# A change to a kernel

A Trainium2 kernel in raw Bass. Each change is traced through the code before it is run; then its result is given, and at the end why.

## The inputs

From the reference program:

~~~python
kernel_name = 'mk_flamingo_gated_d2_seqx_r8_5a8bd6'
~~~

The reference program's inputs, by name, type and shape:

~~~text
x: float32 [2, 512, 128]
ctx_512: float32 [2, 77, 64]
g_xattn: float32 [2]
g_ffn: float32 [2]
L0_xattn_Wq: float32 [128, 1024]
L0_xattn_Wk: float32 [64, 1024]
L0_xattn_Wv: float32 [64, 1024]
L0_xattn_Wo: float32 [1024, 128]
L0_xattn_bo: float32 [128]
L0_ffn_w_gate: float32 [512, 128]
L0_ffn_w_up: float32 [512, 128]
L0_ffn_w_down: float32 [128, 512]
L1_xattn_ln1_g: float32 [128]
L1_xattn_ln1_b: float32 [128]
L1_xattn_ln2_g: float32 [128]
L1_xattn_ln2_b: float32 [128]
L1_xattn_a1_wq: float32 [16, 128, 32]
L1_xattn_a1_wk: float32 [16, 128, 32]
L1_xattn_a1_wv: float32 [16, 128, 32]
L1_xattn_a1_li1_w: float32 [512, 128]
L1_xattn_a1_li1_b: float32 [128]
L1_xattn_a1_lnx_g: float32 [128]
L1_xattn_a1_lnx_b: float32 [128]
L1_xattn_a1_lny_g: float32 [128]
L1_xattn_a1_lny_b: float32 [128]
L1_xattn_a1_ln3_g: float32 [128]
L1_xattn_a1_ln3_b: float32 [128]
L1_xattn_a1_li2_w: float32 [128, 512]
L1_xattn_a1_li2_b: float32 [512]
L1_xattn_a1_li3_w: float32 [512, 128]
L1_xattn_a1_li3_b: float32 [128]
L1_xattn_a2_wq: float32 [16, 128, 32]
L1_xattn_a2_wk: float32 [16, 64, 32]
L1_xattn_a2_wv: float32 [16, 64, 32]
L1_xattn_a2_li1_w: float32 [512, 128]
L1_xattn_a2_li1_b: float32 [128]
L1_xattn_a2_lnx_g: float32 [128]
L1_xattn_a2_lnx_b: float32 [128]
L1_xattn_a2_lny_g: float32 [64]
L1_xattn_a2_lny_b: float32 [64]
L1_xattn_a2_ln3_g: float32 [128]
L1_xattn_a2_ln3_b: float32 [128]
L1_xattn_a2_li2_w: float32 [128, 512]
L1_xattn_a2_li2_b: float32 [512]
L1_xattn_a2_li3_w: float32 [512, 128]
L1_xattn_a2_li3_b: float32 [128]
L1_ffn_Wr: float32 [8, 128]
L1_ffn_W1: float32 [8, 128, 512]
L1_ffn_b1: float32 [8, 512]
L1_ffn_W2: float32 [8, 512, 128]
L1_ffn_b2: float32 [8, 128]
~~~

## The kernel

This version passes the check below. Parts that the changes do not touch are left out, as marked.

~~~python
from contextlib import ExitStack
import numpy as np
import concourse.bass as bass
import concourse.mybir as mybir
from concourse.alu_op_type import AluOpType as ALU
F32 = mybir.dt.float32
F32R = mybir.dt.float32r
BF16 = mybir.dt.bfloat16
ACT = mybir.ActivationFunctionType
AX = mybir.AxisListType
P = 128
NB = 2
NT = 4
TOK = NT * P
# ... lines 15 to 22 left out
D1 = 32
HG = P // D1
NG = H // HG
NGRP = NG * NB
# ... lines 27 to 43 left out
LN_ORDER = [("x", 0), ("x", 1), ("f0", 0), ("f0", 1), ("ln1", 0), ("a1", 0), ("ln1", 1), ("a1", 1),
# ... lines 45 to 49 left out
def build(nc, x, ctx_in, w64, w128, wf0, wa1, wa2, wa2kv, wf1, rows, cols, out):
    with ExitStack() as st:
        def sb(name, shape, dt=F32):
            return st.enter_context(nc.sbuf_tensor(name, shape, dt))
        def sem(name):
            return st.enter_context(nc.semaphore(name))
# ... lines 56 to 60 left out
        sides = sb("sides", [P, 4, 2, TOK])
        xo, xb = (sides[:, w, :, :].rearrange("p b (t n) -> p b t n", t=NT) for w in (2, 3))
# ... lines 63 to 78 left out
        heads_kv = {"l0": context_heads(at_PTc, H * D0 // P), "a2": context_heads(at_PTc, H * D1 // P)}
# ... lines 80 to 105 left out
        all_sides = [side.bitcast(F32R) for side in (first_sides, sides[:, :, :, :], third_sides, sides[:, :, :, :])]
        stack = sb("stack", [P, HG, 2, 2, TOK], F32R)
# ... lines 108 to 130 left out
        rd1 = sb("rd1", [P, HG, NT])
        rdx = xn[:, 0, :, :].rearrange("p t (h d) -> p t h d", d=D1)
# ... lines 133 to 135 left out
        ps = st.enter_context(nc.psum_tensor("ps", [P, 8, TOK], F32))
        BANKS = {"S0": 0, "S1": 1, "S2": 2, "S3": 3, "T0": 4, "T1": 5, "A": 6, "B": 7}
        def bank(res):
            return ps[:, BANKS[res], :]
# ... lines 140 to 159 left out
        proj_ready = sem("proj_ready")
        fold_dve, fold_act = sem("fold_dve"), sem("fold_act")
        vo_dve, vo_act = sem("vo_dve"), sem("vo_act")
        pads_zero = sem("pads_zero")
        nmax_ready, exp_done, pn_ready = sem("nmax_ready"), sem("exp_done"), sem("pn_ready")
        rden_ready = sem("rden_ready")
        ptc_dve, pvc_done = sem("ptc_dve"), sem("pvc_done")
        wsum_ready, ws_ready, wq_ready = sem("wsum_ready"), sem("ws_ready"), sem("wq_ready")
        xq_ready, xqT_ready = sem("xq_ready"), sem("xqT_ready")
        dg_ready, silu_ready = sem("dg_ready"), sem("silu_ready")
        xscale_ready, xround_ready = sem("xscale_ready"), sem("xround_ready")
        hscale_ready, hround_ready = sem("hscale_ready"), sem("hround_ready")
        hq_ready, hqT_ready = sem("hq_ready"), sem("hqT_ready")
# ... lines 173 to 180 stand in the diff
        rd1_ready, rdx_ready = sem("rd1_ready"), sem("rdx_ready")
        RT_ready, OT_ready = sem("RT_ready"), sem("OT_ready")
        gelu_done = sem("gelu_done")
        logits_ready, lexp_done = sem("logits_ready"), sem("lexp_done")
        out_ready, stored = sem("out_ready"), sem("stored")
        block = st.enter_context(nc.Block())
        fulls, frees = {k: 0 for k in BANKS}, {k: 0 for k in BANKS}
        last = {}
        where, filled_when, read_when = {}, {}, {}
        def claim(pe, res, key, read_by=None, filled_by=None):
            if res in last:
                pe.wait_ge(*last[res])
            if read_by is None:
# ... lines 194 to 199 left out
        def filled(ins, key):
            return ins.then_inc(filled_when[key][0], 1)
        def await_bank(eng, key):
            eng.wait_ge(*filled_when[key])
            return where[key]
        def release(ins, key):
            return ins.then_inc(read_when[key][0], 1)
        def nth(site, b):
            return LN_ORDER.index((site, b)) + 1
        def nthT(site, b):
            return LN_TRANSPOSED.index((site, b)) + 1
        def col(name, k=0, n=P):
            return cols_sb[0:n, COL_AT[name] + k:COL_AT[name] + k + 1]
        def row(name):
            n = ROWS.index(name) * P
# ... lines 215 to 217 left out
        def out_bank(site, b):
            return "AB"[(b + (site == "li1")) % 2]
        FOLD = {
            "l0": dict(d=D0, wk=wk0, wv=wv0, wq=lambda k: wqT0[:, k, :], wo=lambda k: wo0[:, k, :],
                       scale=float(D0) ** -0.5),
            "a2": dict(d=D1, wk=wa2kv_sb[:, 0, :], wv=wa2kv_sb[:, 1, :],
                       wq=lambda k: wa2_sb[:, 0, k * P:(k + 1) * P],
                       wo=lambda k: wa2_sb[:, 1, k * P:(k + 1) * P], scale=float(D1) ** -0.5),
# ... lines 226 to 256 left out
        VO_BANKS = {"l0": ("A", "B", "T0"), "a2": ("T0", "T1", "S2")}
        LATE_VO = {"l0": 5, "a2": 7}
        def await_folded_heads(eng, site, kv, ks):
# ... lines 260 to 262 left out
            for n, (f_ks, h) in enumerate(fold_uses(site)):
                if any(k * per + h in heads_of for k in f_ks):
                    _, copied, count = fold_copies[site, kv, n]
# ... lines 266 to 268 left out
        def await_copies(eng, copies, site, part):
            for copier in ("dve", "act"):
                done = [c[1:] for k, c in copies.items() if k[:2] == (site, part) and c[0] == copier]
                if done:
                    eng.wait_ge(*done[-1])
        def proj_before(site, kv):
            first = kv == 0 if site == "l0" else kv == 1
            return sum(2 * n_proj[s] for s in CROSS[:CROSS.index(site)]) + (0 if first else n_proj[site])
        FFN_W = {
            "a1f": (wa1_sb[:, 4, :], wa1_sb[:, 5, :], "a1_li2_b"),
            "a2f": (wa2_sb[:, 2, :], wa2_sb[:, 3, :], "a2_li2_b"),
            "f1": (wf1_sb[:, 0:HID], wf1_sb[:, HID:2 * HID], "f1_b1"),
        }
        NU = NB * NT * 2
        def unit(i):
            return i // 8, i // 2 % 4, i % 2
        PIECES = [[(0, 0), (0, 1), (0, 2), (0, 3)], [(1, 1), (1, 2), (1, 3)], [(2, 2), (2, 3), (3, 3)]]
        NHB = NB * H
        def head(n):
            t, j, e = n // (2 * HG), n % (2 * HG) // 2, n % 2
            return t // 2, j, e, HG * (2 * (t % 2) + e) + j
# ... lines 290 to 300 stand in the diff
                    eng.wait_ge(stacked[j], stack_count(1, j))
        def stack_count(t, j):
            return 16 * 4 * (t if j == 0 else t + 1)
        def value_tile(n):
            return NT + n // 4 - 2 if n % 4 == 0 and 8 <= n <= 20 else None
        def pt_base(n):
            return PT_PITCH * (n % PT_SLOTS)
        def pt_piece(n, piece):
            at_block = pt_base(n) + 3 * piece
            return PT[:, at_block:at_block + (12 if piece == 0 else 9), :]\
                .rearrange("p (j s) n -> p j s n", s=3)[:, :, piece, :]
        def pt_copier(n, piece):
            if piece == 0:
# ... lines 314 to 318 left out
        def _(pe):
            def transposes(key, res, src, n, width=P, parts=P):
                for t in range(n):
                    m = pe.transpose(bank(res)[0:width, t * parts:(t + 1) * parts], src(t), ident[0:parts, 0:parts])
                filled(m, key)
            def ln_transposes(site, b):
                res = "AB"[b]
                claim(pe, res, ("ln", site, b), read_by=(ynT_ready, b + 1) if site == "a1" else
                      (xnT_ready, nthT(site, b)))
                pe.wait_ge(xn_ready, nth(site, b))
                transposes(("ln", site, b), res, lambda t: xn[:, b, t, :], NT)
            def ctx_transposes(name, src, res):
# ... lines 331 to 333 left out
                filled(m, name)
            def project_context(site, kv):
                w = FOLD[site]["wv" if kv else "wk"]
                src = ctxT if site == "l0" else ctxnT
                for n, ks in enumerate(proj_groups(site)):
                    res = f"{'S' if site == 'l0' else 'T'}{n % 2}"
# ... lines 340 to 345 left out
                    filled(m, ("proj", site, kv, n))
            def fold(site, kv, pair_issued=None):
                f, src = FOLD[site], heads_kv[site][kv]
                wx = f["wo" if kv else "wq"]
                banks = ("T0", "T1", "A", "B") if site == "l0" else ("T0", "T1", "S0", "S1")
                uses = fold_uses(site)
                for n in range(0, len(uses), 2):
# ... lines 353 to 357 left out
                    for i, k in enumerate(ks):
                        for m in both:
# ... lines 360 to 362 left out
                            if i == len(ks) - 1:
                                filled(ins, ("fold", site, kv, m))
                    if pair_issued:
                        pair_issued(n // 2)
            def transpose_values(site, b, n, res):
                ks = VO_GROUPS[n]
                await_folded_heads(pe, site, 1, ks)
                pe.wait_ge(pads_zero, (4 + PC_SLOTS) * (CROSS.index(site) + 1))
# ... lines 371 to 373 left out
            def gate_up(n):
# ... lines 375 to 377 left out
                for q in range(2):
                    res = f"S{2 * (n % 2) + q}"
                    claim(pe, res, ("gu", n, q), read_by=None if q else (silu_ready, n + 1))
                    filled(pe.matmul(bank(res), xqT[:, b, t * P:(t + 1) * P], wf0b[:, q, :], start=True, stop=True),
                           ("gu", n, q))
            def xq_transposes(b):
                pe.wait_ge(xq_ready, b + 1)
                res = ("A", "T0")[b]
# ... lines 386 to 388 left out
                filled(m, ("xq", b))
            def cross(site):
                s = CROSS.index(site)
# ... lines 392 to 394 left out
                for i in range(NU + 3):
                    if i < NU:
# ... lines 397 to 399 left out
                        for q in range(2):
                            res = f"S{2 * (i % 2) + q}"
# ... lines 402 to 406 left out
                            filled(m, ("sc", site, i, q))
# ... lines 408 to 413 left out
                    if i >= 3:
# ... lines 415 to 425 left out
                        filled(m, ("out", site, b))
                    if 2 <= i < NU + 2:
                        j = i - 2
                        for res, chunks in (("T1", (0, 1, 2)), ("T0", (3, 4))):
                            claim(pe, res, ("pt", site, j, res),
                                  read_by=(ptc_dve, 2 * (s * NU + j) + 1 + (res == "T0")))
                            if res == "T1":
# ... lines 433 to 436 left out
                    if site == "a2" and i == 6:
                        ln_transposes("a2", 1)
                    if site == "a2" and i == NU:
                        ln_transposes("a2f", 0)
                    if 0 <= i - LATE_VO[site] < len(VO_GROUPS):
                        transpose_values(site, 1, i - LATE_VO[site], "B")
# ... lines 443 to 446 left out
                    if site == "l0" and i == 8:
                        pe.wait_ge(ctxn_ready, 1)
                        ctx_transposes("ctxnT", ctxn, "B")
                    if site == "l0" and i == 4:
                        pe.wait_ge(wsum_ready, 1)
                        claim(pe, "B", "wsum")
                        filled(pe.matmul(bank("B")[:, 0:3], ones[:, :], wsum[:, :], start=True, stop=True), "wsum")
            def ffn(site, b):
                w1, w2, _ = FFN_W[site]
                pe.wait_ge(xnT_ready, nthT(site, b))
                for k in range(NF):
                    res = f"S{k}"
                    claim(pe, res, ("up", site, b, k),
                          read_by=(gelu_done, FFNS.index(site) * NB + b + 1) if k == NF - 1 else None)
                    filled(pe.matmul(bank(res), w1[:, k * P:(k + 1) * P], xnT[:, b, :], start=True, stop=True),
                           ("up", site, b, k))
                if site == "f1":
                    claim(pe, "T0", ("logits", b), read_by=(logits_ready, b + 1))
                    for t in range(NT):
                        m = pe.matmul(bank("T0")[:, t * 8:(t + 1) * 8], xnT[:, b, t * P:(t + 1) * P],
                                      wf1_sb[:, 2 * HID:2 * HID + 8], start=True, stop=True)
                    filled(m, ("logits", b))
            def ffn_down(site, b, tiles=range(NT)):
                w2 = FFN_W[site][1]
                res = out_bank(site, b)
                if tiles[0] == 0:
                    pe.wait_ge(gelu_done, FFNS.index(site) * NB + b + 1)
# ... lines 474 to 478 left out
                if tiles[-1] == NT - 1:
                    filled(m, ("out", site, b))
            pe.wait_ge(pool_consts, 5)
            pe.wait_ge(loaded["ctx"], 16)
            ctx_transposes("ctxT", ctx_sb, "T0")
# ... lines 484 to 488 left out
            ln_transposes("x", 0)
            ln_transposes("x", 1)
            cross("l0")
            gate_up(1)
            for n in range(NB * NT + 4):
                if 1 <= n < NB * NT - 1:
                    gate_up(n + 1)
                if n >= 4:
# ... lines 497 to 505 left out
                    filled(m, ("out", "f0", b))
                if 3 <= n < NB * NT + 3:
                    j = n - 3
                    pe.wait_ge(hq_ready, j + 1)
                    claim(pe, f"T{j % 2}", ("hq", j), read_by=(hqT_ready, j + 1))
                    for k in range(NF):
                        m = pe.transpose(bank16(f"T{j % 2}")[:, k * P:(k + 1) * P],
                                         hqb[:, j % 2, k * P:(k + 1) * P], identb[:, :])
                    filled(m, ("hq", j))
                if n == 2:
                    xq_transposes(1)
            pe.wait_ge(loaded["wa1"], 16)
            def project(m, res):
                which, e, t = projection(m)
                b, g = t // 2, 2 * (t % 2) + e
                if which == "q":
                    pe.wait_ge(xnT_ready, nthT("a1", b))
                else:
                    pe.wait_ge(ynT_ready, b + 1)
                w, src = (wa1_sb[:, 0, :], xnT) if which == "q" else (wa1_sb[:, 1, :], ynT)
                claim(pe, res, ("qk", m), read_by=(lo_ready, m + 1))
                filled(pe.matmul(bank(res), w[:, g * P:(g + 1) * P], src[:, b, :], start=True, stop=True), ("qk", m))
# ... lines 528 to 539 stand in the diff
            def next_T():
                turn[0] += 1
                return f"T{turn[0] % 2}"
            def p_transposes(n, piece):
                res = next_T()
                blocks = PIECES[piece]
                pe.wait_ge(masked, NT * n + max(i for i, _ in blocks) + 1)
                claim(pe, res, ("p1", n, piece), read_by=pt_copier(n, piece))
                transposes(("p1", n, piece), res,
                           lambda q: pring[:, n % 2, blocks[q][0], blocks[q][1] * P:(blocks[q][1] + 1) * P],
                           len(blocks))
            def values(k, key_blocks):
                b = k // NG
                if NT - 1 in key_blocks:
# ... lines 554 to 556 left out
                    n1 = HG * (k + 1)
                    pe.wait_ge(pt_act, n1 + n1 // 2)
                    pe.wait_ge(pt_dve, n1 + n1 // 2)
                    claim(pe, "A", ("o1", k), read_by=(OT_ready, k + 1), filled_by=(pv1_done, k + 1))
                def weighted(jb, h, c0, c1, at_block, start, stop):
                    n = HG * k + h
                    d0 = head(n)[3] * D1
                    return pe.matmul(bank("A")[h * D1:(h + 1) * D1, c0 * P:c1 * P], V[:, b * NT + jb, d0:d0 + D1],
                                     PT[:, pt_base(n) + at_block:pt_base(n) + at_block + c1 - c0, :]
                                     .rearrange("p i n -> p (i n)"), start=start, stop=stop)
                for jb in key_blocks:
                    for h in range(HG):
                        weighted(jb, h, 0, min(jb + 1, NT - 1), 3 * jb, jb == NT - 1, jb == 0)
                if 0 in key_blocks:
                    for h in range(HG):
                        m = weighted(NT - 1, h, NT - 1, NT, 14, True, True)
# ... lines 573 to 579 stand in the diff
                pe.wait_ge(ynT_ready, t // NT + 1)
                claim(pe, res, ("v", t), read_by=((V_act, V_dve)[t % 2], t // 2 + 1))
                filled(pe.matmul(bank(res), ynT[:, t // NT, t % NT * P:(t % NT + 1) * P], wa1_sb[:, 2, :],
                                 start=True, stop=True), ("v", t))
# ... lines 584 to 591 stand in the diff
                claim(pe, res, ("out", "li1", b))
                for t in range(NT):
                    for g in range(NG):
                        m = pe.matmul(bank(res)[:, t * P:(t + 1) * P], hid[:, b, g, t * P:(t + 1) * P],
                                      wa1_sb[:, 3, g * P:(g + 1) * P], start=(g == 0), stop=(g == NG - 1))
                filled(m, ("out", "li1", b))
            for n in range(NHB + 2):
                k = n // HG - 1
                if n < NHB:
                    scores(n, 0)
                    scores(n, 1)
                if 1 <= n <= NHB:
                    p_transposes(n - 1, 0)
# ... lines 605 to 617 stand in the diff
                    sums_transposes(k)
                if n >= HG and n % HG == 2:
                    values(k, (3,))
                if n >= HG and n < NHB and n % HG == 3:
                    values(k, (1, 0))
                if n == NHB + 1:
# ... lines 624 to 630 stand in the diff
                if n == NHB:
                    li1(0)
            pe.wait_ge(ctxT_ready, 2)
            project_context("a2", 1)
            li1(1)
            ln_transposes("a1f", 0)
            project_context("a2", 0)
            pe.wait_ge(loaded["wa2"], 16)
            tiles_with_pair = {1: range(0, 1), 2: range(1, 2), 3: range(2, NT)}
            def down_beside_fold(b):
                def pair_issued(n):
                    if n in tiles_with_pair:
                        ffn_down("a1f", b, tiles_with_pair[n])
                return pair_issued
            ffn("a1f", 0)
            ln_transposes("a1f", 1)
# ... lines 647 to 651 left out
            ln_transposes("a2", 0)
            cross("a2")
            ffn("a2f", 0)
            ln_transposes("a2f", 1)
# ... lines 656 to 659 left out
            ln_transposes("f1", 0)
            ffn("f1", 0)
            ln_transposes("f1", 1)
            ffn("f1", 1)
            ffn_down("f1", 0)
            ffn_down("f1", 1)
        @block.sync
        def _(sp):
            sp.dma_start(ctx_sb[:, :, :], ctx_in).then_inc(loaded["ctx"], 16)
            sp.dma_start(wk0, w64[:, 0:H * D0]).then_inc(loaded["wk"], 16)
            sp.dma_start(wv0, w64[:, H * D0:2 * H * D0]).then_inc(loaded["wv"], 16)
            sp.dma_start(early[:, 0:1024], w128[:, 0:H * D0]).then_inc(loaded["wq"], 16)
            sp.dma_start(r[:, :, :, :], x).then_inc(loaded["x"], 16)
            sp.dma_start(early[:, 1024:2048], w128[:, H * D0:2 * H * D0]).then_inc(loaded["wo"], 16)
            sp.dma_start(rows_sb[:, :], rows.to_broadcast([P, NROW])).then_inc(loaded["rows"], 16)
            sp.dma_start(cols_sb[:, :], cols).then_inc(loaded["cols"], 16)
# ... lines 676 to 694 stand in the diff
            sp.dma_start(wf1_sb, wf1).then_inc(loaded["wf1"], 16)
            for b in range(NB):
                sp.wait_ge(out_ready, b + 1)
                sp.dma_start(out[:, b, :, :], xo[:, b, :, :]).then_inc(stored, 16)
            sp.wait_ge(stored, 16 * NB)
        @block.gpsimd
        def _(pool):
            pool.memset(ident[:, :], 0.0).then_inc(pool_step, 1)
            pool.memset(ones[:, :], 1.0).then_inc(pool_consts, 1)
            pool.memset(minus_half[:, :], -0.5).then_inc(pool_consts, 1)
            pool.wait_ge(pool_step, 1)
            pool.affine_select(out=ident[:, :], in_=ident[:, :], compare_op=ALU.not_equal, fill=1.0, base=0,
                               pattern=[[-1, P]], channel_multiplier=1).then_inc(pool_consts, 1)
# ... lines 708 to 717 left out
            def ternary(q, k):
                tmp = wq_f[:, q % 2, :]
                if k == 0:
# ... lines 721 to 723 left out
                    pool.tensor_scalar(tmp, wf0_sb[:, q, :], winv[:, q:q + 1], MAGIC, ALU.mult, ALU.add)\
# ... lines 725 to 728 left out
            def output_bias(j):
                if j == 0:
                    pool.wait_ge(loaded["rows"], 16)
                    pool.wait_ge(gates_ready, 1)
                    pool.tensor_scalar(bo_tg[:, :], row("bo"), tg[:, 0:1], None, ALU.mult).then_inc(bo_scaled, 1)
# ... lines 734 to 746 left out
            def cross(site):
                s = CROSS.index(site)
                for j in range(NU):
                    pool.wait_ge(rden_ready, s * NU + j + 1)
                    pv = Pc[:, j % PC_SLOTS, :].rearrange("p (h s) -> p h s", s=HS)[:, :, 0:M]
                    pool.tensor_tensor(pv, pv, rden[:, j % 4, :].unsqueeze(2).to_broadcast([P, 8, M]),
                                       ALU.mult).then_inc(pn_ready, 1)
# ... lines 754 to 769 left out
            for j in range(NB * NT):
                pool.wait_ge(hround_ready, j + 1)
                if j >= 2:
                    await_bank(pool, ("hq", j - 2))
# ... lines 774 to 776 left out
            power("a1", batches=[0])
            power("ln1", batches=[1])
            for n in range(NHB):
# ... lines 780 to 784 left out
                if n % HG == HG - 1:
                    k = n // HG
# ... lines 787 to 789 left out
                    pool.tensor_copy(rdx[:, :, :, :], rd1[:, :, :].rearrange("p h t -> p t h").unsqueeze(3)
                                     .to_broadcast([P, NT, HG, D1])).then_inc(rdx_ready, 1)
                if n == 0:
                    power("a1", batches=[1])
            power("a1f", batches=[0])
            power("a1f", batches=[1])
            pool.wait_ge(pv1_done, NGRP)
# ... lines 797 to 803 left out
        def _(act):
# ... lines 805 to 814 left out
            def ln_evac(site, b, names=None, dst=None, last=True):
                key = ("ln", site, b)
                res = await_bank(act, key)
# ... lines 818 to 827 left out
            def project_context(site, kv):
                if site == "a2":
                    act.wait_ge(pv1_done, NGRP - 1)
                for n, ks in enumerate(proj_groups(site)):
                    key = ("proj", site, kv, n)
                    res = await_bank(act, key)
# ... lines 834 to 836 left out
            def fold(site, kv):
                f = FOLD[site]
                for n, (ks, h) in enumerate(fold_uses(site)):
                    if fold_copies[site, kv, n][0] == "act":
                        key = ("fold", site, kv, n)
                        dst, src = folded(site, kv, ks, h, bank(await_bank(act, key)))
                        release(act.activation(dst, src, ACT.Copy, scale=f["scale"] if kv == 0 else 1.0), key)
            def copy_transposed_values(site, b):
                for n, ks in enumerate(VO_GROUPS):
                    if vo_copies[site, b, n][0] == "act":
                        key = ("vo", site, b, n)
                        res = await_bank(act, key)
# ... lines 849 to 860 left out
            def xq_evac(b):
                await_bank(act, ("xq", b))
                release(act.activation(xqT[:, b, :], bank16(where["xq", b])[:, 0:TOK], ACT.Copy), ("xq", b))
            def cross(site):
                s = CROSS.index(site)
                act.wait_ge(pads_zero, (4 + PC_SLOTS) * (s + 1))
                for i in range(NU + 1):
# ... lines 868 to 879 left out
                    if site == "l0" and i == 8:
                        act.wait_ge(loaded["cols"], 16)
                        res = await_bank(act, "ctxnT")
# ... lines 883 to 891 left out
            def gelu(site, b, names=None):
                for k in range(NF):
# ... lines 894 to 896 left out
                    res = await_bank(act, key)
                    release(act.activation(hid[:, b, k, :], bank(res), ACT.Gelu, bias=col(FFN_W[site][2], k)), key)
            await_bank(act, "ctxT")
            release(act.activation(ctxT[:, :], bank("T0")[0:CD, 0:NB * M], ACT.Copy), "ctxT")
# ... lines 901 to 908 left out
            def silu(n):
                b, t = n // NT, n % NT
                act.wait_ge(dg_ready, b + 1)
                res = await_bank(act, ("gu", n, 0))
# ... lines 913 to 921 left out
            for n in range(NB * NT + 3):
# ... lines 923 to 927 left out
                if n >= 3:
# ... lines 929 to 931 left out
                    res = await_bank(act, ("hq", j))
# ... lines 933 to 940 left out
            def high_half(m):
                which, e, t = projection(m)
                halves_free(act, m)
                res = await_bank(act, ("qk", m))
                act.activation(part(which + "h", t)[:, e, :], bank(res), ACT.Copy,
                               scale=float(D1) ** -0.5 if which == "q" else 1.0).then_inc(hi_ready, 1)
            def sums_across(k):
                if k:
                    act.wait_ge(OT_ready, k)
                res = await_bank(act, ("rt", k))
                release(act.activation(RT[:, :], bank(res), ACT.Copy), ("rt", k))
            def copy_values(t):
                key = ("v", t)
                res = await_bank(act, key)
                release(act.activation(V[:, t, :], bank(res), ACT.Copy), key)
            def a1_evac(b):
                ln_evac("a1", b, ("a1_lnx_g", "a1_lnx_b"), last=False)
                ln_evac("a1", b, ("a1_lny_g", "a1_lny_b"), dst=ynT)
            def pt_copy(n, piece):
                key = ("p1", n, piece)
                res = await_bank(act, key)
                if n >= PT_SLOTS:
                    act.wait_ge(pv1_done, (n - PT_SLOTS) // HG + 1)
                src = bank(res)[:, 0:len(PIECES[piece]) * P].rearrange("p (j n) -> p j n", n=P)
                release(act.activation(pt_piece(n, piece), src, ACT.Copy), key)
            a1_evac(0)
# ... lines 967 to 973 stand in the diff
                if value_tile(n - 1) and value_tile(n - 1) % 2 == 0:
                    copy_values(value_tile(n - 1))
                for u in range(2):
                    if n < NHB:
                        for i in range(2 * u, 2 * u + 2):
                            act.wait_ge(nm1_ready, NT * n + i + 1)
                            release(act.activation(pring[:, n % 2, i, :], bank(f"S{i}"), ACT.Exp,
                                                   bias=nm1[:, n % 8, i:i + 1], accum_out=den1[:, n % 8, i:i + 1]),
                                    ("s1", n, i))
                    if u == 0 and 1 <= n <= NHB and n % 2 == 0:
                        pt_copy(n - 1, 2)
# ... lines 985 to 996 stand in the diff
            preload(ACT.Gelu)
            gelu("a1f", 0, ("a1_ln3_g", "a1_ln3_b"))
            gelu("a1f", 1)
            copy_transposed_values("a2", 0)
            ln_evac("a2", 0, ("a2_lnx_g", "a2_lnx_b"))
            preload(ACT.Exp)
            cross("a2")
            for site, names in (("a2f", ("a2_ln3_g", "a2_ln3_b")), ("f1", None)):
                if site == "a2f":
                    preload(ACT.Gelu)
                else:
                    ln_evac(site, 0, names)
                gelu(site, 0, names)
# ... lines 1010 to 1015 left out
        def _(dve):
# ... lines 1017 to 1029 left out
            def ln_stats(site, b, src):
# ... lines 1031 to 1037 left out
                dve.tensor_scalar(var[:, b, :], mv[:, b, :, 1], scale, offset, ALU.mult, ALU.add)\
                    .then_inc(var_ready, 1)
            def ln_norm(site, b, src, affine=None, dst=None):
                dve.wait_ge(rstd_ready, nth(site, b))
                if affine is None:
                    for t in range(NT):
                        ins = dve.tensor_scalar(xn[:, b, t, :], src[:, b, t, :], mv[:, b, t, 0:1],
                                                rstd[:, b, t:t + 1], ALU.subtract, ALU.mult)
                else:
                    for t in range(NT):
                        did(dve.scalar_tensor_tensor(dst[:, b, t, :], src[:, b, t, :], mv[:, b, t, 0:1],
                                                     row(affine[0]), ALU.subtract, ALU.mult))
                    settle()
                    for t in range(NT):
                        ins = dve.scalar_tensor_tensor(dst[:, b, t, :], dst[:, b, t, :], rstd[:, b, t:t + 1],
                                                       row(affine[1]), ALU.mult, ALU.add)
                ins.then_inc(xn_ready, 1)
                dve.wait_ge(xn_ready, nth(site, b))
            def ln1_gain(b):
                for t in range(NT):
                    did(dve.scalar_tensor_tensor(x1[:, b, t, :], r[:, b, t, :], mv[:, b, t, 0:1], row("ln1_g"),
                                                 ALU.subtract, ALU.mult))
            def ln1_bias(b):
                settle()
                dve.wait_ge(rstd_ready, nth("ln1", b))
                for t in range(NT):
                    ins = dve.scalar_tensor_tensor(x1[:, b, t, :], x1[:, b, t, :], rstd[:, b, t:t + 1],
                                                   row("ln1_b"), ALU.mult, ALU.add)
                    if t < NT - 1:
                        did(ins)
                ins.then_inc(xn_ready, 1)
                dve.wait_ge(xn_ready, nth("ln1", b))
            def ln2_gain(b, tiles):
                for t in tiles:
                    did(dve.scalar_tensor_tensor(x1[:, b, t, :], xo[:, b, t, :], mv[:, b, t, 0:1], row("ln2_g"),
                                                 ALU.subtract, ALU.mult))
            def ln2_bias(b, tiles):
                settle()
                dve.wait_ge(rstd_ready, nth("ln2", b))
                for t in tiles:
                    ins = dve.scalar_tensor_tensor(x1[:, b, t, :], x1[:, b, t, :], rstd[:, b, t:t + 1],
                                                   row("ln2_b"), ALU.mult, ALU.add)
# ... lines 1080 to 1089 left out
            def fold(site, kv, part=range(H)):
                f = FOLD[site]
                for n, (ks, h) in enumerate(fold_uses(site)):
                    if n in part and fold_copies[site, kv, n][0] == "dve":
                        key = ("fold", site, kv, n)
                        dst, src = folded(site, kv, ks, h, bank(await_bank(dve, key)))
                        release(dve.tensor_scalar(dst, src, f["scale"] if kv == 0 else 1.0, None, ALU.mult), key)
            def copy_transposed_values(site, b, groups):
                for n in groups:
                    if vo_copies[site, b, n][0] == "dve":
                        ks = VO_GROUPS[n]
                        key = ("vo", site, b, n)
                        res = await_bank(dve, key)
                        release(dve.tensor_copy(VO[:, b, ks[0]:ks[-1] + 1, :].rearrange("p k n -> p (k n)"),
                                                bank(res)[:, 0:len(ks) * P]), key)
            def mean_weights():
                await_bank(dve, "wsum")
                read_out(dve.tensor_scalar(wmean[:, :], bank("B")[:, 0:3], 1.0 / (P * HID), 1e-5, ALU.mult, ALU.max),
# ... lines 1108 to 1113 left out
            def cross(site):
                s = CROSS.index(site)
                for i in range(NU + 2):
                    j = i - 2
                    if i < NU:
                        for q in range(2):
                            await_bank(dve, ("sc", site, i, q))
# ... lines 1121 to 1130 left out
                    if j >= 0:
                        if s * NU + j >= 4:
                            dve.wait_ge(pvc_done, s * NU + j - 3)
                        for res, k0, k1 in (("T1", 0, 3), ("T0", 3, 5)):
                            key = ("pt", site, j, res)
                            await_bank(dve, key)
# ... lines 1137 to 1174 left out
            def out4(site, b):
                key = ("out", site, b)
                return bank(await_bank(dve, key)).rearrange("p (t n) -> p t n", t=NT), key
# ... lines 1178 to 1195 left out
            def l0_out(b):
# ... lines 1197 to 1199 left out
                read_out(dve.scalar_tensor_tensor(r[:, b, :, :], src, tg[:, 0:1], r[:, b, :, :],
                                                  ALU.mult, ALU.add), key)
                settle()
            def scale_x(b):
                did(dve.tensor_reduce(amx[:, b, :], xn[:, b, :, :], AX.X, ALU.max, apply_absolute_value=True))
                settle()
                did(dve.tensor_scalar(amx[:, b, :], amx[:, b, :], 1e-5, 1.0 / 127.0, ALU.max, ALU.mult))
                settle()
                dve.reciprocal(ainv[:, b, :], amx[:, b, :]).then_inc(xscale_ready, 1)
                dve.tensor_scalar(dg[:, b, :], amx[:, b, :], wmean[:, 0:1], None, ALU.mult).then_inc(dg_ready, 1)
                did(dve.tensor_scalar(du[:, b, :], amx[:, b, :], wmean[:, 1:2], None, ALU.mult))
            def f0_out(b):
                did(dve.tensor_scalar(dout[:, b, :], hmx[:, b, :], wmean[:, 2:3], tg[:, 2:3], ALU.mult, ALU.mult))
                settle()
                src, key = out4("f0", b)
                for t in range(NT):
                    ins = dve.scalar_tensor_tensor(r[:, b, t, :], src[:, t, :], dout[:, b, t:t + 1],
                                                   r[:, b, t, :], ALU.mult, ALU.add)
# ... lines 1218 to 1230 left out
            for b in range(NB):
                ins = dve.tensor_scalar(ctxn[:, b, :], ctx_sb[:, b, :], cmv[:, b, 0:1], crstd[:, b:b + 1],
                                        ALU.subtract, ALU.mult)
# ... lines 1234 to 1236 left out
            for n in range(NB * NT + 1):
                if n < NB * NT:
                    b, t = n // NT, n % NT
                    res = await_bank(dve, ("gu", n, 1))
# ... lines 1241 to 1243 left out
                    read_out(dve.scalar_tensor_tensor(h_in[:, n % 4, :], bank(res), du[:, b, t:t + 1],
                                                      sg[:, n % 2, :], ALU.mult, ALU.mult), ("gu", n, 1))
                if 1 <= n <= NB * NT:
                    bj, tj = (n - 1) // NT, (n - 1) % NT
                    dve.wait_ge(dve_step, steps[0])
                    did(dve.tensor_scalar(hmx[:, bj, tj:tj + 1], hmx[:, bj, tj:tj + 1], 1e-5, 1.0 / 127.0,
                                          ALU.max, ALU.mult))
# ... lines 1251 to 1259 left out
                if n == 1:
                    ln_norm("f0", 1, r)
                    scale_x(1)
                if n == 6:
                    f0_out(0)
                    ln_stats("ln1", 0, r)
            ln_norm("ln1", 0, r, ("ln1_g", "ln1_b"), x1)
            def low_half(m):
                which, e, t = projection(m)
                scale = float(D1) ** -0.5 if which == "q" else 1.0
                dve.wait_ge(hi_ready, m + 1)
                halves_free(dve, m)
                res = await_bank(dve, ("qk", m))
# ... lines 1273 to 1278 stand in the diff
                release(dve.tensor_copy(V[:, t, :], bank(res)), key)
            ln_stats("a1", 0, x1)
            ln_norm("a1", 0, x1)
# ... lines 1282 to 1292 stand in the diff
                if n >= PT_SLOTS:
                    dve.wait_ge(pv1_done, (n - PT_SLOTS) // HG + 1)
                src = bank(res)[:, 0:len(PIECES[piece]) * P].rearrange("p (j n) -> p j n", n=P)
                release(dve.tensor_copy(pt_piece(n, piece), src), key)
            def inverse_sums(k):
                dve.wait_ge(exp1_done, NT * HG * (k + 1))
                if k:
                    dve.wait_ge(rdx_ready, k)
                j0 = HG * k % 8
                dve.reciprocal(rd1[:, :, :], den1[:, j0:j0 + HG, :]).then_inc(rd1_ready, 1)
# ... lines 1303 to 1310 stand in the diff
                release(dve.tensor_tensor(hid[:, k // NG, k % NG, :], bank("A"), RT[:, :], ALU.mult),
                        ("o1", k))
            for n in range(NHB + 2):
                for u in range(2):
                    if n < NHB:
                        for i in range(2 * u, 2 * u + 2):
                            await_bank(dve, ("s1", n, i))
                            dve.tensor_reduce(nm1[:, n % 8, i:i + 1], bank(f"S{i}"), AX.X, ALU.max,
                                              negate=True).then_inc(nm1_ready, 1)
                    if 1 <= n <= NHB and (u == 0 or n % 2):
                        pt_copy(n - 1, 1 + u)
                    if u == 0 and HG <= n <= NHB and n % HG == 0:
                        inverse_sums(n // HG - 1)
                    if u == 0 and value_tile(n - 1) and value_tile(n - 1) % 2:
# ... lines 1325 to 1332 stand in the diff
                if n >= HG and n < NHB and n % HG == 3:
                    normalise(n // HG - 1)
                if n == NHB:
                    for j in range(HG):
                        dve.wait_ge(stacked[j], stack_count(3, j))
                    for b in range(NB):
                        did(dve.tensor_tensor(xb[:, b, :, :], x1[:, b, :, :], row4("a1_li1_b"), ALU.add))
                    settle()
                    add_to_xb(0, "li1")
                    ln_stats("a1f", 0, xo)
                if n == NHB + 1:
                    normalise(NGRP - 1)
            ln_norm("a1f", 0, xo)
# ... lines 1346 to 1363 left out
            for b in range(NB):
                did(dve.scalar_tensor_tensor(r[:, b, :, :], xb[:, b, :, :], tg[:, 1:2], r[:, b, :, :],
                                             ALU.mult, ALU.add))
            settle()
            def a2_out(b):
                src, key = out4("a2f", b)
                read_out(dve.scalar_tensor_tensor(r[:, b, :, :], src, tg[:, 1:2], r[:, b, :, :], ALU.mult, ALU.add),
# ... lines 1371 to 1373 left out
            for b in range(NB):
                await_bank(dve, ("logits", b))
                src = bank("T0")[:, 0:NT * 8].rearrange("p (t e) -> p t e", e=8)
# ... lines 1377 to 1380 left out
            for b in range(NB):
# ... lines 1382 to 1386 left out
                did(dve.tensor_tensor(pg[:, b, :], le[:, b, :, 7], lsum[:, b, :], ALU.mult))
                settle()
                did(dve.tensor_scalar(pg[:, b, :], pg[:, b, :], tg[:, 3:4], None, ALU.mult))
            settle()
            for b in range(NB):
                for t in range(NT):
                    did(dve.scalar_tensor_tensor(r[:, b, t, :], row("b2"), pg[:, b, t:t + 1], r[:, b, t, :],
                                                 ALU.mult, ALU.add))
            settle()
            for b in range(NB):
                src, key = out4("f1", b)
                for t in range(NT):
                    ins = dve.scalar_tensor_tensor(xo[:, b, t, :], src[:, t, :], pg[:, b, t:t + 1], r[:, b, t, :],
                                                   ALU.mult, ALU.add)
                ins.then_inc(out_ready, 1)
def kernel(**inp):
# ... lines 1403 to 1410 left out
    def heads_in_turn(w):
        order = [HG * (2 * (t % 2) + e) + j for t in range(2) for j in range(HG) for e in range(2)]
        return w.reshape(H, D1, -1)[order].reshape(w.shape)
    def tall(v):
        v = v if v.size % P == 0 else np.concatenate([v, np.zeros(P - v.size, v.dtype)])
        return v.reshape(-1, P).T
    L1, pre = "L1_xattn_", {"a1": "L1_xattn_a1_", "a2": "L1_xattn_a2_"}
    row_of = {"bo": a["L0_xattn_bo"], "ln1_g": a[L1 + "ln1_g"], "ln1_b": a[L1 + "ln1_b"],
              "a1_li1_b": a[pre["a1"] + "li1_b"], "a1_li3_b": a[pre["a1"] + "li3_b"],
# ... lines 1420 to 1422 left out
    data = {
# ... lines 1424 to 1426 left out
        "w128": np.concatenate([chunks(a["L0_xattn_Wq"].T).reshape(P, -1), chunks(a["L0_xattn_Wo"]).reshape(P, -1)], 1),
        "wf0": np.stack([a["L0_ffn_w_gate"].T, a["L0_ffn_w_up"].T,
                         chunks(a["L0_ffn_w_down"].T).reshape(P, -1)], 1),
        "wa1": np.stack([heads(a[pre["a1"] + w]) for w in ("wq", "wk", "wv")]
                        + [chunks(heads_in_turn(a[pre["a1"] + "li1_w"])).reshape(P, -1), a[pre["a1"] + "li2_w"],
                           chunks(a[pre["a1"] + "li3_w"]).reshape(P, -1)], 1),
        "wa2": np.stack([chunks(heads(a[pre["a2"] + "wq"]).T).reshape(P, -1),
                         chunks(a[pre["a2"] + "li1_w"]).reshape(P, -1), a[pre["a2"] + "li2_w"],
                         chunks(a[pre["a2"] + "li3_w"]).reshape(P, -1)], 1),
        "wa2kv": np.stack([heads(a[pre["a2"] + "wk"]), heads(a[pre["a2"] + "wv"])], 1),
        "wf1": np.concatenate([a["L1_ffn_W1"][E], chunks(a["L1_ffn_W2"][E]).reshape(P, -1), a["L1_ffn_Wr"].T], 1),
# ... lines 1438 to 1449 left out
~~~

## The check

Each version is built for the chip and then run in the instruction-level simulator with its race detector on. The run must end, and the outputs must be finite and agree with the reference within bounds. A version can fail by a data race, a semaphore race, a deadlock, NaN or inf, wrong values, a read of memory that it has not written, or a refusal by the build. The simulator fills memory that was never written with NaN and refuses most reads of bytes that still belong to an earlier tile. The race detector takes semaphore waits and drains, with what follows from them, as order. Queue order serves between TensorE's matmuls and transposes, except in the row-tile case below; on another engine it does not order a compute instruction's write after an earlier compute instruction's read, whatever the distance. It also counts as data races, when nothing orders them, two engines on one PSUM bank and 32-partition quadrant, reads included; two matmuls from different row tiles of one tiling mode into one bank and quadrant; and two Pool instructions in which different Q7 cores both read or both write the same 16 partitions, the cores being counted from each operand's start partition. A wait on an engine's compute instruction covers its earlier compute instructions. Most reads of SBUF or PSUM bytes last written under another tensor's name are refused, padding included.

## Change 1, to the kernel above

~~~diff
--- before.py
+++ after.py
@@ -173,8 +173,8 @@
         f0_done = sem("f0_done")
         hi_ready = sem("hi_ready")
         lo_ready = sem("lo_ready")
+        plain_ready = sem("plain_ready")
         stacked = [sem(f"stacked{j}") for j in range(HG)]
-        first_stack = [sem(f"first_stack{e}") for e in range(2)]
         V_act, V_dve = sem("V_act"), sem("V_dve")
         nm1_ready, exp1_done, masked = sem("nm1_ready"), sem("exp1_done"), sem("masked")
         pt_act, pt_dve, pv1_done = sem("pt_act"), sem("pt_dve"), sem("pv1_done")
@@ -290,11 +290,13 @@
         def projection(m):
             return "qk"[m % 2], m // 2 % 2, m // 4
         def next_projections(n):
-            if n in (0, 2):
-                return [(4 + n, "B"), (5 + n, "A")]
+            if 1 <= n <= 4:
+                return [(3 + n, "AB"[n % 2])]
             return [(5 + n // 2, "B")] if n % 2 == 0 and 6 <= n <= 20 else []
         def part(name, t):
             return all_sides[t][:, ("qh", "ql", "kh", "kl").index(name), :, :]
+        def plain(which):
+            return sides[0:D1, "qk".index(which), :, :]
         def halves_free(eng, m):
             if projection(m)[2] == 3:
                 for j in range(HG):
@@ -528,12 +530,15 @@
             def scores(n, i):
                 b, j, e, _ = head(n)
                 claim(pe, f"S{i}", ("s1", n, i), read_by=(exp1_done, NT * n + i + 1))
-                if i == 0:
-                    if n < 2:
-                        pe.wait_ge(first_stack[n], 16 * 4)
-                    elif e == 0:
-                        t = n // (2 * HG)
-                        pe.wait_ge(stacked[j], stack_count(t, j))
+                if n < 2:
+                    if i == 0:
+                        pe.wait_ge(plain_ready, 2 * n + 2)
+                    filled(pe.matmul(bank(f"S{i}"), plain("q")[:, e, i * P:(i + 1) * P], plain("k")[:, e, :],
+                                     start=True, stop=True), ("s1", n, i))
+                    return
+                if i == 0 and e == 0:
+                    t = n // (2 * HG)
+                    pe.wait_ge(stacked[j], stack_count(t, j))
                 filled(pe.matmul(bank(f"S{i}"), stack[:, j, 0, e, i * P:(i + 1) * P], stack[:, j, 1, e, :],
                                  start=True, stop=True), ("s1", n, i))
             turn = [0]
@@ -573,7 +578,7 @@
                     filled(m, ("o1", k))
             def sums_transposes(k):
                 pe.wait_ge(rdx_ready, k + 1)
-                res = "A" if k < NGRP - 1 else "B"
+                res = "B" if k == NGRP - 1 else "A" if k else next_T()
                 claim(pe, res, ("rt", k), read_by=(RT_ready, k + 1))
                 transposes(("rt", k), res, lambda t: rdx[:, t, :, :].rearrange("p h d -> p (h d)"), NT)
             def project_values(t, res):
@@ -584,8 +589,6 @@
             ln_transposes("a1", 0)
             for m in range(4):
                 project(m, ("S0", "S2", "A", "B")[m])
-            for t in range(2):
-                project_values(t, f"T{t % 2}")
             def li1(b):
                 pe.wait_ge(OT_ready, NG * (b + 1))
                 res = out_bank("li1", b)
@@ -605,13 +608,9 @@
                     p_transposes(n - 1, 1)
                 if n >= HG and n < NHB and n % HG == 3:
                     values(k, (2,))
-                if n == 0:
-                    project_values(2, "T0")
                 if n < NHB:
                     scores(n, 2)
                     scores(n, 3)
-                if n == 0:
-                    project_values(3, "T1")
                 if 1 <= n <= NHB:
                     p_transposes(n - 1, 2)
                 if n >= HG and n % HG == 1:
@@ -624,7 +623,9 @@
                     values(k, (3, 2, 1, 0))
                 for m, res in next_projections(n):
                     project(m, res)
-                if n == 4:
+                if 2 <= n < 2 + NT:
+                    project_values(n - 2, next_T())
+                if n == 5:
                     ln_transposes("a1", 1)
                 if value_tile(n):
                     project_values(value_tile(n), "A")
@@ -676,19 +677,17 @@
             sp.dma_start(wf0_sb, wf0).then_inc(loaded["wf0"], 16)
             sp.dma_start(wa1_sb[:, :, :], wa1).then_inc(loaded["wa1"], 16)
             sp.dma_start(wa2kv_sb[:, :, :], wa2kv).then_inc(loaded["wa2kv"], 16)
-            def stack_up(t, j, e0, e1, done):
+            def stack_up(t, j):
                 for c, sides_of in enumerate((slice(0, 4, 2), slice(0, 4, 3), slice(1, 3), slice(1, 4, 2))):
-                    sp.dma_start(stack[c * D1:(c + 1) * D1, j, :, e0:e1, :].bitcast(F32),
-                                 all_sides[t][j * D1:(j + 1) * D1, sides_of, e0:e1, :].bitcast(F32)).then_inc(done, 16)
-            for e in range(2):
-                sp.wait_ge(lo_ready, 2 * e + 2)
-                stack_up(0, 0, e, e + 1, first_stack[e])
+                    sp.dma_start(stack[c * D1:(c + 1) * D1, j, :, :, :].bitcast(F32),
+                                 all_sides[t][j * D1:(j + 1) * D1, sides_of, :, :].bitcast(F32))\
+                        .then_inc(stacked[j], 16)
             for t in range(NGRP // 2):
                 for j in range(1 if t == 0 else 0, HG):
                     if t:
                         await_bank(sp, ("s1", 2 * HG * (t - 1) + 2 * j + 1, NT - 1))
                     sp.wait_ge(lo_ready, 4 * t + 4)
-                    stack_up(t, j, 0, 2, stacked[j])
+                    stack_up(t, j)
             for j in range(HG):
                 sp.wait_ge(stacked[j], stack_count(3, j))
             sp.dma_start(wa2_sb, wa2).then_inc(loaded["wa2"], 16)
@@ -967,7 +966,6 @@
             for m in range(4):
                 high_half(m)
             preload(ACT.Exp)
-            copy_values(0)
             for n in range(NHB + 2):
                 if 1 <= n <= NHB:
                     pt_copy(n - 1, 0)
@@ -985,12 +983,12 @@
                     if u == 0:
                         for m, _ in next_projections(n - 1):
                             high_half(m)
-                if n == 0:
-                    copy_values(2)
+                    if u == 0 and n == 6:
+                        a1_evac(1)
+                if n in (2, 4):
+                    copy_values(n - 2)
                 if n >= HG and n % HG == 1:
                     sums_across(n // HG - 1)
-                if n == 5:
-                    a1_evac(1)
             project_context("a2", 1)
             ln_evac("a1f", 0, ("a1_ln3_g", "a1_ln3_b"))
             project_context("a2", 0)
@@ -1273,6 +1271,11 @@
                 ins = dve.scalar_tensor_tensor(part(which + "l", t)[:, e, :], bank(res), scale,
                                                part(which + "h", t)[:, e, :].bitcast(F32), ALU.mult, ALU.subtract)
                 release(ins, ("qk", m))
+            def plain_copy(m):
+                which, e, _ = projection(m)
+                src = bank(await_bank(dve, ("qk", m)))[0:D1, :]
+                dve.tensor_scalar(plain(which)[:, e, :], src, float(D1) ** -0.5 if which == "q" else 1.0, None,
+                                  ALU.mult).then_inc(plain_ready, 1)
             def copy_values(t):
                 key = ("v", t)
                 res = await_bank(dve, key)
@@ -1282,11 +1285,13 @@
             f0_out(1)
             ln_stats("ln1", 1, r)
             ln1_gain(1)
-            low_half(0)
-            ln1_bias(1)
-            for m in range(1, 4):
+            for m in range(2):
+                plain_copy(m)
                 low_half(m)
-            copy_values(1)
+            plain_copy(2)
+            low_half(2)
+            low_half(3)
+            plain_copy(3)
             def pt_copy(n, piece):
                 key = ("p1", n, piece)
                 res = await_bank(dve, key)
@@ -1303,8 +1308,6 @@
             def normalise(k):
                 dve.wait_ge(RT_ready, k + 1)
                 if k == 0:
-                    for e in range(2):
-                        dve.wait_ge(first_stack[e], 16 * 4)
                     for j in range(1, HG):
                         dve.wait_ge(stacked[j], stack_count(0, j))
                 await_bank(dve, ("o1", k))
@@ -1325,8 +1328,11 @@
                         copy_values(value_tile(n - 1))
                 for m, _ in next_projections(n - 1):
                     low_half(m)
+                if n in (3, 5):
+                    copy_values(n - 2)
                 if n == 0:
-                    copy_values(3)
+                    ln1_bias(1)
+                if n == 1:
                     ln_stats("a1", 1, x1)
                 if n == 2:
                     ln_norm("a1", 1, x1)
~~~

### Trace

1. The hunks, in order.
- Semaphores: `first_stack` goes, `plain_ready` arrives.
- `next_projections`: n = 1..4 now give m = 4..7 on banks B, A, B, A. `plain(which)` names `sides[0:32, 0 or 1, :, :]`.
- `scores`: n < 2 uses `plain`, with K = 32, instead of `stack`.
- `sums_transposes`: k = 0 takes a T bank.
- Value tiles 0..3 move to n = 2..5 on T banks, and `ln_transposes("a1", 1)` moves to n == 5.
- `stack_up` loses its e arguments and its t = 0, j = 0 call.
- ACT: `copy_values(0)` and `copy_values(2)` move to n = 2 and 4, and `a1_evac(1)` moves to n = 6 at u = 0.
- DVE: `plain_copy` is new and is interleaved with `low_half`. `ln1_bias(1)`, `ln_stats("a1", 1, x1)` and `copy_values(1)` and `copy_values(3)` move, and `normalise(0)` drops two waits.

2. Which projections feed the plain copies? `projection(m)` returns `"qk"[m % 2], m // 2 % 2, m // 4`. So m = 0 is q with e = 0, m = 1 is k with e = 0, m = 2 is q with e = 1, and m = 3 is k with e = 1, all with t = 0. Their banks come from `("S0", "S2", "A", "B")[m]`. Head 0 needs m = 0 and 1, and head 1 needs m = 2 and 3. `pe.wait_ge(plain_ready, 2 * n + 2)` asks for 2 and 4, and the DVE increments in the order 0, 1, 2, 3. The counts fit, and every byte that `plain` reads is written before its wait passes.

3. Are the operands legal? `sides` is F32 and the output is fp32 PSUM. The stationary operand is 32 by 128 and the moving operand 32 by 512, one bank. `plain_copy` is a DVE tensor_scalar with one PSUM input at partition 0 and an SBUF output at partition 0. Nothing here is refused.

4. Does t = 1 overwrite `plain` too early? `part("qh", 1)` and `part("ql", 1)` are `sides[:, 0]` and `sides[:, 1]`, the same bytes. The first such write is `high_half(4)`, behind the fill of ("qk", 4). On PE, `project(4, "B")` comes at the end of trip n = 1, after `scores(0, *)` and `scores(1, *)`. A wait on that matmul covers PE's earlier reads, and the last of those sat behind `plain_ready` >= 4. That line orders both the reads and the plain writes.

5. `plain_copy(3)` follows `low_half(3)`, whose release is what frees bank B. Can PE refill B under it? The next B user is `project(4, "B")` at n = 1, which claims with lo_ready >= 4. In the same trip `scores(1, 0)` has already waited for plain_ready >= 4, given only by `plain_copy(3)`. PE therefore cannot reach B early. For m = 0..2 the copy precedes the `low_half` that frees the bank, so the release covers it.

6. Who else reads those banks meanwhile? ACT runs `high_half(m)` for m = 0..3. It does `halves_free(act, m)`, whose printed waits sit under `if projection(m)[2] == 3`, then `res = await_bank(act, ("qk", m))`, then an activation reading all of `bank(res)`. DVE's `low_half(m)` first does `dve.wait_ge(hi_ready, m + 1)`, so its read comes after ACT's. Does `plain_copy` do likewise? Its only wait is in `src = bank(await_bank(dve, ("qk", m)))[0:D1, :]`, the matmul's fill.

7. By hand for m = 0, bank S0. PE's matmul completes and the fill semaphore rises. ACT is past `a1_evac(0)` and starts its Copy of S0, partitions 0..127. DVE is past `ln1_gain(1)`, which brings no wait on hi_ready, and starts its tensor_scalar on S0, partitions 0..31. Both take their start from the same fill, and neither waits for the other. Is there an order by another route, with ACT after DVE? ACT's printed waits just before this read come from PE's fill; no printed ACT wait before it is on `plain_ready` or `lo_ready`. With DVE after ACT? hi_ready >= 1 is first waited for in `low_half(0)`, after `plain_copy(0)`. So the two reads of S0, quadrant 0, are unordered.

8. The same for the others. `plain_copy(1)` has hi_ready >= 1 behind it, from `low_half(0)`, while ACT's read of S2 is the second increment: unordered. `plain_copy(2)` has hi_ready >= 2 behind it and reads A, whose ACT read gives the third: unordered. `plain_copy(3)` follows `low_half(3)` with hi_ready >= 4, so it is ordered. Three of the four copies meet ACT on one bank and quadrant. The Trainium skill's PSUM page says that a ScalarE read together with a VectorE read of one bank and 32-partition quadrant raises the collision error, reads included.

9. The stack. With t = 0, j = 0 gone, `stack_count(0, 0)` is 0 and j = 0 first counts at t = 1: 64. Head n = 2 (j = 1, e = 0) waits for stacked[1] >= 64, which is given. Head n = 8 waits for stacked[0] >= 64, given by t = 1. The sums agree, and the two dropped waits in `normalise` guarded DMAs that no longer exist.

10. The moved value tiles and LN work. PE fills v0 at the end of n = 2, ACT copies it in trip 2 after its exponentials, and DVE copies v1 in trip 3 after its own work. PE can reach each fill without that tile's own copy, and later T claims wait on these copies. `ln_transposes("a1", 1)` at n = 5 claims B; `project(8, "B")` at n = 6 waits for ynT_ready = 2, given by `a1_evac(1)` in ACT's trip 6 after exponentials whose scores PE has issued already. `ln1_bias(1)` at n = 0 precedes `ln_stats("a1", 1, x1)` at n = 1. No cycle appears. The wait lines of `values` are left out, so V's guard cannot be read there.

11. Weighing. The counts, the reuse of `sides` and the moved blocks hold as far as printed. The fault met first is in the new DVE copies: `plain_copy(0)` and `high_half(0)` both read bank S0, quadrant 0, with only the matmul's fill before each. The missing order does not depend on timing, and it precedes the attention loop. The forecast is a data race, a PSUM bank conflict between DVE and ACT.

Verdict before the run: it fails with a data race (chance of passing: 4 in 100).

### Result

The version failed with a data race.

~~~text
PsumBankConflict: PSUM bank conflict (core 0): Activation READ(ps) and the earlier DVE READ(ps) both use PSUM bank 0, partitions 0-31, and nothing orders them: the earlier instruction is DVE instruction #241 and engine Activation is only synchronized with DVE instructions through #222.
Prior Instruction I-4386 : DVE TensorScalarPtr wait:S[full_S0]>=17 out=[dt.float32@sides_set:[[4096, 32], [1, 512]]] in=[dt.float32@ps_set:[[4096, 32], [1, 512]], 0.1767766952966369] op0=AluOpType.mult reverse0=False op1=AluOpType.bypass reverse1=False apply_transpose=False is_tensor_scalar_addr=False is_scalar_tensor_tensor=False is_tensor_tensor_scan=False negate_second_output=False  update:S[plain_ready]++1
Current Instruction I-3220 : ACT Activation wait:S[full_S0]>=17 out=[dt.float32r@hid_set:[[4096, 128], [1, 512]]] in=[dt.float32@ps_set:[[4096, 128], [1, 512]], 0, 0.1767766952966369, 0] func=ActivationFunctionType.Copy  update:S[hi_ready]++1
~~~

## Trying a fix

Steps 6 to 8 found it. DVE #241, `I-4386`, is `plain_copy(0)`; `I-3220` is `high_half(0)`, both reading `ps` bank 0 after `full_S0` >= 17. The repair must put each plain copy after ACT's read, m = 1 and 2 included: `hi_ready` already counts those reads.

~~~diff
--- before.py
+++ after.py
@@ -1274,4 +1274,5 @@
             def plain_copy(m):
                 which, e, _ = projection(m)
+                dve.wait_ge(hi_ready, m + 1)
                 src = bank(await_bank(dve, ("qk", m)))[0:D1, :]
                 dve.tensor_scalar(plain(which)[:, e, :], src, float(D1) ** -0.5 if which == "q" else 1.0, None,
~~~

The wait puts ACT's read of S0, S2 and A before the matching plain copy; for m = 3 it is already met. No cycle arises: `low_half(m)` already takes the same wait, and ACT's printed waits there need only PE's fills. The remaining risk is a fault the first one hid, such as an earlier user of `sides` in left-out lines or the guard on V in `values`. The printed counts hold, so a pass is likely. Chance of passing: 88 in 100.

The patched version failed with a data race.

~~~text
RaceCondition: Single-core race (core 0)
READ(xn) without proper synchronization with prior op WRITE(xn) which is Activation instruction #225, but this READ is only synchronized with Activation instructions through #219.
Prior Instruction I-3304 : ACT Activation wait:S[full_T1]>=34 out=[dt.float32@xn_set+512:[[1024, 128], [1, 512]]] in=[dt.float32@ps_set+2560:[[4096, 128], [1, 512]], 0, 1, 0] func=ActivationFunctionType.Copy  update:S[RT_ready]++1
Current Instruction I-801 :  PE Matmult wait:S[xn_ready]>=8 out=[dt.float32@ps_set+3584:[[4096, 128], [1, 128]]] in=[dt.float32@ident_set:[[128, 128], [1, 128]], dt.float32@xn_set+512:[[1024, 128], [1, 128]]] start_tensor_calc=True stop_tensor_calc=True is_transpose=True tile_size=(128, 128) tile_position=(0, 0) 
~~~

### A second try, on top of the first

The first fault is gone; the run now reaches trip n = 5, where a fault it hid shows. `I-801` writes `ps` at 3584 = 7 * 512, bank B, behind `xn_ready` >= 8: it is the transpose of `xn[:, 1, 0, :]` in `ln_transposes("a1", 1)`. `I-3304` is `sums_across(0)`, whose `RT` lies at offset 512 of `xn`, the same bytes. The change put the transposes at the end of trip 5, behind `sums_transposes(0)` in that trip, so ACT may overwrite their input as soon as T1 is filled. Step 10 missed this alias. Reordering must restore the transposes before that fill; a wait would only order the read after the overwrite. Trip 4 does it: B's previous user is then `project(6, "B")` of trip 3, freed by `low_half(6)` in DVE's trip 4.

~~~diff
--- before.py
+++ after.py
@@ -626,5 +626,5 @@
                 if 2 <= n < 2 + NT:
                     project_values(n - 2, next_T())
-                if n == 5:
+                if n == 4:
                     ln_transposes("a1", 1)
                 if value_tile(n):
~~~

PE then issues the transposes before the sums of trip 5, so ACT's wait on T1's fill covers their reads of `xn`. No cycle appears: B needs `lo_ready` >= 7, which ACT and DVE give in their trips 4 from scores PE has already issued, and `xn_ready` = 8 comes in DVE's trip 2. B stays held until `a1_evac(1)`, before `project(8, "B")`. The left-out guard on V and other shared storage remain the risk. Chance of passing: 85 in 100.

The patched version passed the check.

The pass confirms the added wait and the restored trip together, though the patched version was not run on a chip. It cures both faults. What it gives up is the overlap of the plain copies with ACT's reads and the delay of the transposes to trip 5.

"a wait would only order the read after the overwrite" is false: a wait in ACT's `sums_across(0)` for the fill of ("ln", "a1", 1) would order the overwrite after the read; it was not run. Nor is it true that the repair "must put each plain copy after ACT's read": for m = 0 to 2, ACT's `high_half(m)` could wait for `plain_ready` >= m + 1 instead, which was not run either.

## Why change 1 failed

The deciding rule is the bank-conflict rule in the first message. The Trainium skill's PSUM page agrees: two engines on one bank and quadrant at the same time collide, and a ScalarE read with a VectorE read raised the hardware error when the streams overlapped, with mostly wrong data read. A chip run whose two reads overlap would therefore be harmed.

Before the change DVE read these projections only through `low_half`, whose own wait on `hi_ready` put it after ACT.

The wait that the first try added did not suffice alone. The second rule is that storage shared by two values may be overwritten only after the last read of the old one. Before the change `ln_transposes("a1", 1)` stood in trip 4, and `sums_across(0)` waits for a PE fill of trip 5, which covers PE's earlier reads.

The trace in hindsight. Step 7 decided the first fault: both engines start from the same fill of S0, and `hi_ready` is first awaited only in `low_half(0)`.

Steps 8 and 9 hold. Step 8's `plain_copy(1)` and `plain_copy(2)` have only hi_ready >= 1 and >= 2 behind them. Step 9's 64 is 16 * 4 * 1 for both heads named. Step 10's ynT_ready = 2 reaches `project(8, "B")` through the claim on B.

Step 10 asked of the moved transposes only whether a wait could fail to be met, not who else writes their input. The second run showed that `RT` shares those bytes of `xn`, so step 11's claim that the moved blocks hold was right for the printed lines only: the declaration of `RT` is left out. Step 10 also left the guard on V open; the patched version passed with it unchanged.

To carry over. When a change adds a second consumer of a PSUM bank on another engine, check that one of the two waits for the other's completion, in either order, and not only for the matmul's fill, because two engines' reads of one bank and quadrant also collide. When it moves a read later, check also what is next written into the same storage, under whatever name.
